# A change to a kernel

A Trainium2 kernel in Tile for eight cores. Each change is traced through the code before it is run; then its result is given, and at the end why.

## The inputs

From the reference program:

~~~python
kernel_name = 'mk_seq_preln_d1_jaxref_r4_123956'
~~~

The reference program's inputs, by name, type and shape, before any split over the cores:

~~~text
L0_attn_hidden_states: bfloat16 [2, 2048, 256]
L0_attn_Wq: bfloat16 [256, 256]
L0_attn_bq: bfloat16 [256]
L0_attn_Wqa: bfloat16 [256, 16]
L0_attn_bqa: bfloat16 [16]
L0_attn_Wk: bfloat16 [256, 256]
L0_attn_bk: bfloat16 [256]
L0_attn_Wka: bfloat16 [256, 16]
L0_attn_bka: bfloat16 [16]
L0_attn_Wt: bfloat16 [256, 256]
L0_attn_bt: bfloat16 [256]
L0_ffn_norm_weight: bfloat16 [256]
L0_ffn_router_w: bfloat16 [8, 256]
L0_ffn_sw1: bfloat16 [256, 1024]
L0_ffn_sb1: bfloat16 [1024]
L0_ffn_sw2: bfloat16 [1024, 256]
L0_ffn_sb2: bfloat16 [256]
L0_ffn_ew1: bfloat16 [8, 256, 1024]
L0_ffn_eb1: bfloat16 [8, 1024]
L0_ffn_ew2: bfloat16 [8, 1024, 256]
L0_ffn_eb2: bfloat16 [8, 256]
~~~

## The kernel

This version passes the check below.

~~~python
from contextlib import ExitStack
from concourse import mybir
from concourse.replica_groups import get_cc_xor_peer_info
import concourse.bass as bass
bf = mybir.dt.bfloat16
f32 = mybir.dt.float32
i16 = mybir.dt.int16
i32 = mybir.dt.int32
u32 = mybir.dt.uint32
ALU = mybir.AluOpType
ACT = mybir.ActivationFunctionType
AX = mybir.AxisListType
ENG = mybir.EngineType
def input_shard_spec():
    return {"L0_attn_hidden_states": ("core_a", ("core_b", "hbm"), None)}
def kernel(tc, ins, outs):
    nc = tc.nc
    out = outs[0]
    G = [list(range(8))]
    V, S, P, T = nc.vector, nc.scalar, nc.gpsimd, nc.tensor
    pid = V.partition_id()
    b4 = V.snap((pid // 4) * 4, min_val=0, max_val=4)
    b4s = S.snap((S.partition_id() // 4) * 4, min_val=0, max_val=4)
    x_in = ins["L0_attn_hidden_states"]
    def after(late, early):
        tc.add_manual_dep(late.ins, early.ins.name,
                          mybir.DependencyInfo(mybir.DependencyClass.Sync, mybir.DependencyReason.DATA), reason="pace")
    with ExitStack() as es:
        cp = es.enter_context(tc.sbuf_pool(name="const", bufs=1))
        wp = es.enter_context(tc.sbuf_pool(name="wts", bufs=1))
        sp = es.enter_context(tc.sbuf_pool(name="work", bufs=1))
        pacc = es.enter_context(tc.psum_pool(name="pacc", bufs=1))
        pmm = es.enter_context(tc.psum_pool(name="pmm", bufs=1))
        psm = es.enter_context(tc.psum_pool(name="psm", bufs=1))
        es.enter_context(tc.manual_schedule(engines={ENG.PE, ENG.SP, ENG.DVE, ENG.Activation, ENG.Pool}))
        turn = {"mm": 0, "sm": 0, "g": 0, "xga": 0}
        def ring(pool, shape, dt, name, n):
            turn[name] += 1
            return pool.tile(shape, dt, name=name, tag=f"{name}{turn[name] % n}")
        def mm(shape, dt=f32):
            return ring(pmm, shape, dt, "mm", 4)
        def sm(shape, dt=f32):
            return ring(psm, shape, dt, "sm", 2)
        def wt(name, shape):
            return wp.tile(shape, bf, name=name)
        bj = cp.tile([128, 10], f32, name="bj")
        V.memset(bj[:], 0.0)
        V.tensor_copy(bj[:, 8:9], bj[:, bass.ds(b4, 1)])
        kd = "(k p) n -> p k n"
        xb = sp.tile([128, 4, 256], bf, name="xb")
        xsrc = x_in[0].rearrange("(p a) d -> p a d", a=4)
        Wq, Wk, Wt_ = wt("Wq", [128, 2, 256]), wt("Wk", [128, 2, 256]), wt("Wt", [128, 2, 256])
        Wqa, Wka = wt("Wqa", [128, 2, 16]), wt("Wka", [128, 2, 16])
        nc.sync.dma_start(out=xb[:, 0:2], in_=xsrc[:, 0:2])
        nc.scalar.dma_start(out=Wq[:], in_=ins["L0_attn_Wq"][:, :].rearrange(kd, p=128))
        nc.sync.dma_start(out=xb[:, 2:4], in_=xsrc[:, 2:4])
        nc.scalar.dma_start(out=Wqa[:], in_=ins["L0_attn_Wqa"][:, :].rearrange(kd, p=128))
        nc.sync.dma_start(out=Wk[:], in_=ins["L0_attn_Wk"][:, :].rearrange(kd, p=128))
        vecs = wt("vecs", [128, 4, 2])
        nc.sync.dma_start(out=Wka[:], in_=ins["L0_attn_Wka"][:, :].rearrange(kd, p=128))
        for i, n in enumerate(("L0_attn_bq", "L0_attn_bk", "L0_ffn_norm_weight", "L0_attn_bt")):
            nc.sync.dma_start(out=vecs[:, i], in_=ins[n][:].rearrange("(k p) -> p k", p=128))
        nc.sync.dma_start(out=Wt_[:], in_=ins["L0_attn_Wt"][:, :].rearrange(kd, p=128))
        rw, rows = wt("rw", [8, 256]), wt("rows", [128, 256])
        P.memset(rows[:], 0.0)
        nc.sync.dma_start(out=rw[:], in_=ins["L0_ffn_router_w"][:, :])
        for i, n in enumerate(("L0_attn_bq", "L0_attn_bt")):
            nc.sync.dma_start(out=rows[i:i + 1, :], in_=ins[n][:].unsqueeze(0))
        sb1, eb1, eb2, sb2 = wt("sb1", [8, 128]), wt("eb1", [64, 128]), wt("eb2", [8, 256]), wt("sb2", [128, 256])
        sw1, sw2 = wt("sw1", [128, 2, 1024]), wt("sw2", [128, 8, 256])
        w2r = "(m p) n -> p m n"
        early = wp.tile([128, 4, 2048], bf, name="ew_early", tag="ew_early")
        ew1 = [early[:, 2 * e].rearrange("p (k n) -> p k n", k=2) for e in range(2)]
        ew2 = [early[:, 2 * e + 1].rearrange("p (m n) -> p m n", m=8) for e in range(2)]
        ew1 += [wt(f"ew1_{e}", [128, 2, 1024])[:] for e in range(2, 8)]
        ew2 += [wt(f"ew2_{e}", [128, 8, 256])[:] for e in range(2, 8)]
        def load_big(t, src, gate):
            after(nc.sync.dma_start(out=t, in_=src), gate)
        def load_expert(e, which, gate):
            if which == 1:
                load_big(ew1[e], ins["L0_ffn_ew1"][e].rearrange(kd, p=128), gate)
            else:
                load_big(ew2[e], ins["L0_ffn_ew2"][e].rearrange(w2r, m=8), gate)
        onesb = cp.tile([128, 128], bf, name="onesb")
        P.memset(onesb[:], 1.0)
        identb = cp.tile([128, 128], bf, name="identb")
        P.affine_select(out=identb[:], in_=onesb[:], compare_op=ALU.is_equal, fill=0.0, base=0,
                        pattern=[[-1, 128]], channel_multiplier=1)
        cneg = cp.tile([128, 256], bf, name="cneg")
        P.memset(cneg[:], -1.0 / 256.0)
        Cm = cp.tile([128, 2, 256], bf, name="Cm")
        P.affine_select(out=Cm[:], in_=cneg[:].unsqueeze(1).to_broadcast([128, 2, 256]), compare_op=ALU.not_equal,
                        fill=255.0 / 256.0, base=0, pattern=[[128, 2], [-1, 256]], channel_multiplier=1)
        expo = cp.tile([128, 4], f32, name="expo")
        P.memset(expo[:], -0.5)
        mone = cp.tile([128, 4], f32, name="mone")
        P.memset(mone[:], -1.0)
        onesf = cp.tile([128, 128], f32, name="onesf")
        P.memset(onesf[:], 1.0)
        warm = cp.tile([128, 1], f32, name="warm")
        S.activation(warm[:], onesb[:, 0:1], ACT.Exp)
        S.copy(bj[:, 9:10], bj[:, bass.ds(b4s, 1)])
        st = sp.tile([128, 4, 6], f32, name="st")
        mv = sp.tile([128, 4, 2], f32, name="mv")
        rs1 = sp.tile([128, 4], f32, name="rs1")
        xT = sp.tile([128, 2, 512], bf, name="xT")
        def tr_w(W):
            pt = mm([128, 2, 256], bf)
            for ki in range(2):
                for ko in range(2):
                    T.transpose(pt[:, ko, ki * 128:(ki + 1) * 128], W[:, ki, ko * 128:(ko + 1) * 128], identb[:])
            return pt
        def center(W, transposed):
            pt = mm([128, 2, 256])
            for j in range(2):
                for k in range(2):
                    if transposed:
                        T.matmul(pt[:, j], lhsT=W[:, k, j * 128:(j + 1) * 128], rhs=Cm[:, k], start=(k == 0), stop=(k == 1))
                    else:
                        T.matmul(pt[:, j], lhsT=Cm[:, k, j * 128:(j + 1) * 128], rhs=W[:, k], start=(k == 0), stop=(k == 1))
            return pt
        def wtile(name):
            return wp.tile([128, 2, 256], bf, name=name)
        def proj(Wc, a, pt):
            for k in range(2):
                T.matmul(pt[:], lhsT=xT[:, k, a * 128:(a + 1) * 128], rhs=Wc[:, k], start=(k == 0), stop=(k == 1))
        def stats(a):
            V.bn_stats(out=st[:, a], in_=xb[:, a])
            V.bn_aggr(out=mv[:, a], in_=st[:, a])
        def xT_half(h):
            pt = mm([128, 2, 256], bf)
            for a in range(2):
                for k in range(2):
                    T.transpose(pt[:, k, a * 128:(a + 1) * 128], xb[:, 2 * h + a, k * 128:(k + 1) * 128], identb[:])
            return pt
        def warm_pe(n):
            pt = mm([128, 128])
            for _ in range(n):
                T.matmul(pt[:], lhsT=onesb[:], rhs=onesb[:], start=True, stop=True)
        warm_pe(17)
        p0 = xT_half(0)
        S.copy(xT[:, :, 0:256], p0[:])
        pWqT = center(Wq, True)
        WqTc = wtile("WqTc")
        S.copy(WqTc[:], pWqT[:])
        p1 = xT_half(1)
        ve1 = sp.tile([128, 4], f32, name="ve1")
        def bn(a):
            V.bn_stats(out=st[:, a], in_=xb[:, a])
        def ag(a):
            V.bn_aggr(out=mv[:, a], in_=st[:, a])
        def rstd(h):
            sl = slice(2 * h, 2 * h + 2)
            V.tensor_scalar(out=ve1[:, sl], in0=mv[:, sl, 1], scalar1=1e-5, scalar2=None, op0=ALU.add)
            P.tensor_tensor(out=rs1[:, sl], in0=ve1[:, sl], in1=expo[:, sl], op=ALU.pow)
        bn(0)
        bn(1)
        ag(0)
        ag(1)
        bn(2)
        rstd(0)
        bn(3)
        ag(2)
        ag(3)
        rstd(1)
        V.tensor_copy(xT[:, :, 256:512], p1[:])
        hm0 = cp.tile([128, 2, 16], f32, name="hm0")
        hm = cp.tile([128, 2, 16], f32, name="hm")
        P.affine_select(out=hm0[:], in_=onesf[:, :32].rearrange("p (k h) -> p k h", k=2), compare_op=ALU.is_ge, fill=0.0, base=0,
                        pattern=[[128, 2], [-16, 16]], channel_multiplier=1)
        P.affine_select(out=hm[:], in_=hm0[:], compare_op=ALU.is_ge, fill=0.0, base=15,
                        pattern=[[-128, 2], [16, 16]], channel_multiplier=-1)
        warm_pe(3)
        pf = sm([128, 2, 16])
        for ki in range(2):
            for ko in range(2):
                T.matmul(pf[:, ki], lhsT=WqTc[:, ko, ki * 128:(ki + 1) * 128], rhs=Wqa[:, ko], start=(ko == 0), stop=(ko == 1))
        Wqq = sp.tile([128, 2, 16], bf, name="Wqq")
        V.tensor_scalar(out=Wqq[:], in0=pf[:], scalar1=0.25, scalar2=None, op0=ALU.mult)
        Wqc = wtile("Wqc")
        def center_rows(j):
            pt = mm([128, 256])
            for k in range(2):
                T.matmul(pt[:], lhsT=Cm[:, k, j * 128:(j + 1) * 128], rhs=Wq[:, k], start=(k == 0), stop=(k == 1))
            S.copy(Wqc[:, j], pt[:])
        center_rows(0)
        triu = cp.tile([128, 128], bf, name="triu")
        P.affine_select(out=triu[:], in_=onesb[:], compare_op=ALU.is_gt, fill=0.0, base=0,
                        pattern=[[1, 128]], channel_multiplier=-1)
        iot = cp.tile([128, 256], i16, name="iot")
        P.iota(iot[:], pattern=[[1, 256]], base=0, channel_multiplier=0)
        reset = cp.tile([128, 4, 9], f32, name="reset")
        P.memset(reset[:], 1.0)
        P.memset(reset[:, :, 0:1], 0.0)
        mask9 = cp.tile([128, 4, 9], bf, name="mask9")
        P.memset(mask9[:], 0.0)
        mask = mask9[:, :, 1:9]
        xt = [sp.tile([128, 2, 512], bf, name=f"xt{a}") for a in range(4)]
        for a in range(4):
            P.memset(xt[a][:, :, 256:512], 0.0)
        io8 = cp.tile([128, 8, 8], f32, name="io8")
        P.iota(io8[:], pattern=[[0, 8], [1, 8]], base=0, channel_multiplier=0, allow_small_or_imprecise_dtypes=True)
        def score_mm(LT, W):
            ps = sm([128, 4, 16])
            for a in range(4):
                for k in range(2):
                    T.matmul(ps[:, a], lhsT=LT[:, k, a * 128:(a + 1) * 128], rhs=W[:, k], start=(k == 0), stop=(k == 1))
            return ps
        def b4h(ap):
            return ap.unsqueeze(1).to_broadcast([128, 4, 16])
        def soft_max(ps, tag, fill1, fill2, fill3):
            sc = sp.tile([128, 4, 16], f32, name="sc" + tag)
            V.tensor_tensor(out=sc[:], in0=ps[:], in1=rs1[:].unsqueeze(2).to_broadcast([128, 4, 16]), op=ALU.mult)
            m16 = sp.tile([128, 16], bf, name="m16" + tag)
            V.tensor_reduce(out=m16[:], in_=sc[:].rearrange("p a h -> p h a"), axis=AX.X, op=ALU.max)
            pT = sm([16, 128], bf)
            T.transpose(pT[:], m16[:], identb[:])
            fill1()
            nm = sp.tile([16, 1], bf, name="nm" + tag)
            V.tensor_reduce(out=nm[:], in_=pT[:], axis=AX.X, op=ALU.max, negate=True)
            pa = sm([128, 2, 3, 16])
            T.matmul(pa[:, :, 2], lhsT=nm[:].to_broadcast([16, 128]), rhs=identb[:16, :16].unsqueeze(1).to_broadcast([16, 2, 16]), start=True, stop=True)
            fill2()
            d = sp.tile([128, 4, 16], f32, name="d" + tag)
            V.tensor_tensor(out=d[:], in0=sc[:], in1=b4h(pa[:, 0, 2]), op=ALU.add)
            E = sp.tile([128, 4, 16], bf, name="E" + tag)
            S.activation(E[:], d[:], ACT.Exp)
            fill3()
            return E, pa
        def pool_send(E, pa, tok, tag):
            for j in range(2):
                for a in range(4):
                    T.matmul(pa[:, j, 0], lhsT=tok[:, a, j * 128:(j + 1) * 128], rhs=E[:, a], start=(a == 0), stop=(a == 3))
            for a in range(4):
                T.matmul(pa[:, :, 1], lhsT=onesb[:], rhs=E[:, a].unsqueeze(1).to_broadcast([128, 2, 16]), start=(a == 0), stop=(a == 3))
            t = sp.tile([128, 2, 3, 16], f32, name="t" + tag)
            V.tensor_tensor(out=t[:], in0=pa[:], in1=hm[:].unsqueeze(2).to_broadcast([128, 2, 3, 16]), op=ALU.mult)
            pay = sp.tile([128, 6], f32, name="pay" + tag)
            V.tensor_reduce(out=pay[:], in_=t[:].rearrange("p k j h -> p (k j) h"), axis=AX.X, op=ALU.add)
            al = sp.tile([128, 8, 6], f32, name="al" + tag)
            with tc.collective(replica_groups=G, shared_outs=[al[:]], sems=1) as cc:
                (recv,) = cc.sems
                inc = cc.remote_dma_broadcast_einops(al[:], pay[:], remote_sem=recv, repeat="R p f -> S p R f")
                cc.wait_inc(recv, inc, acquire=[al[:]])
            return al
        def combine(al, tag):
            my = al[:, bass.ds(b4, 4), :].rearrange("p r (k j) -> p r k j", k=2)
            my_s = al[:, bass.ds(b4s, 4), :].rearrange("p r (k j) -> p r k j", k=2)
            M = sp.tile([128, 2], f32, name="M" + tag)
            first = V.tensor_reduce(out=M[:], in_=my[:, :, :, 2].rearrange("p r k -> p k r"), axis=AX.X, op=ALU.min)
            F2 = sp.tile([128, 4, 2], f32, name="F2" + tag)
            for k in range(2):
                S.activation(F2[:, :, k], my_s[:, :, k, 2], ACT.Exp, scale=-1.0, bias=M[:, k:k + 1])
            W = sp.tile([128, 4, 2, 2], f32, name="W" + tag)
            V.tensor_tensor(out=W[:], in0=my[:, :, :, 0:2], in1=F2[:].unsqueeze(3).to_broadcast([128, 4, 2, 2]), op=ALU.mult)
            R = sp.tile([128, 2, 2], f32, name="R" + tag)
            V.tensor_reduce(out=R[:], in_=W[:].rearrange("p r k j -> p k j r"), axis=AX.X, op=ALU.add)
            ri = sp.tile([128, 2], f32, name="ri" + tag)
            V.reciprocal(ri[:], R[:, :, 1])
            return R[:, :, 0], ri, first
        Qt = sp.tile([128, 4, 256], bf, name="Qt")
        Kt = sp.tile([128, 4, 256], bf, name="Kt")
        Wkc = wtile("Wkc")
        def evac_tok(eng, dst, a, pt):
            if eng is S:
                S.activation(dst[:, a], pt[:], ACT.Copy, scale=rs1[:, a:a + 1])
            else:
                V.tensor_scalar(out=dst[:, a], in0=pt[:], scalar1=rs1[:, a:a + 1], scalar2=None, op0=ALU.mult)
        ps = score_mm(xT, Wqq)
        center_rows(1)
        def tok_tile(Wc, dst, a, eng):
            pt = mm([128, 256])
            proj(Wc, a, pt)
            return lambda: evac_tok(eng, dst, a, pt)
        late = []
        def fq1():
            tok_tile(Wqc, Qt, 0, S)()
            tok_tile(Wqc, Qt, 1, S)()
        def fq2():
            late.append(tok_tile(Wqc, Qt, 2, V))
            late.append(tok_tile(Wqc, Qt, 3, S))
            late.append(center(Wk, False))
        def fq3():
            late[0]()
            late[1]()
            S.copy(Wkc[:], late[2][:])
        Eq, paq = soft_max(ps, "q", fq1, fq2, fq3)
        alq = pool_send(Eq, paq, Qt, "q")
        vecf = cp.tile([128, 4, 2], f32, name="vecf")
        V.tensor_copy(vecf[:], vecs[:])
        bqb = sp.tile([128, 2, 128], bf, name="bqb")
        btb = sp.tile([128, 2, 128], bf, name="btb")
        for k in range(2):
            P.tensor_scalar(out=bqb[:, k], in0=onesb[:], scalar1=vecf[:, 0, k:k + 1], scalar2=None, op0=ALU.mult)
            P.tensor_scalar(out=btb[:, k], in0=onesb[:], scalar1=vecf[:, 3, k:k + 1], scalar2=None, op0=ALU.mult)
        Wka25 = sp.tile([128, 2, 16], f32, name="Wka25")
        V.tensor_scalar(out=Wka25[:], in0=Wka[:], scalar1=0.25, scalar2=None, op0=ALU.mult)
        Wkab = sp.tile([128, 2, 16], f32, name="Wkab")
        V.tensor_tensor(out=Wkab[:], in0=Wka25[:], in1=vecf[:, 0].unsqueeze(2).to_broadcast([128, 2, 16]), op=ALU.mult)
        kT = sp.tile([128, 2, 512], bf, name="kT")
        pkT = []
        for j in range(2):
            pt = mm([128, 512])
            for k in range(2):
                T.matmul(pt[:], lhsT=Wkc[:, k, j * 128:(j + 1) * 128], rhs=xT[:, k], start=(k == 0), stop=(k == 1))
            pkT.append(pt)
        S.copy(kT[:, 0], pkT[0][:])
        num1, ri1, g1 = combine(alq, "q")
        S.copy(kT[:, 1], pkT[1][:])
        after(nc.sync.dma_start(out=sb1[:], in_=ins["L0_ffn_sb1"][:].rearrange("(m p) -> m p", m=8)), g1)
        after(nc.sync.dma_start(out=eb2[:], in_=ins["L0_ffn_eb2"][:, :]), g1)
        load_big(sw1[:], ins["L0_ffn_sw1"][:, :].rearrange(kd, p=128), g1)
        load_big(sw2[:], ins["L0_ffn_sw2"][:, :].rearrange(w2r, m=8), g1)
        Wa = sp.tile([128, 2, 16], bf, name="Wa")
        Wan = sp.tile([128, 2, 16], f32, name="Wan")
        V.tensor_tensor(out=Wan[:], in0=Wka25[:], in1=num1.unsqueeze(2).to_broadcast([128, 2, 16]), op=ALU.mult)
        for k in range(2):
            V.scalar_tensor_tensor(out=Wa[:, k], in0=Wan[:, k], scalar=ri1[:, k:k + 1], in1=Wkab[:, k], op0=ALU.mult, op1=ALU.add)
        for a in range(4):
            tok_tile(Wkc, Kt, a, S)()
        qT = sp.tile([128, 2, 512], bf, name="qT")
        def q_transposed(k):
            pt = mm([128, 512], bf)
            for a in range(4):
                T.transpose(pt[:, a * 128:(a + 1) * 128], Qt[:, a, k * 128:(k + 1) * 128], identb[:])
            S.activation(qT[:, k], pt[:], ACT.Identity, bias=vecf[:, 0, k:k + 1])
        warm_pe(3)
        ps = score_mm(kT, Wa)
        q_transposed(0)
        pq = sp.tile([128, 2], f32, name="pq")
        pr1 = sp.tile([128, 2], f32, name="pr1")
        V.tensor_tensor(out=pr1[:], in0=num1, in1=ri1[:], op=ALU.mult)
        bkq = sp.tile([128, 2], f32, name="bkq")
        x1p = [pacc.tile([128, 2, 256], f32, name=f"x1p{h}") for h in range(2)]
        def x1(a):
            return x1p[a % 2][:, a // 2]
        def acc_mm(a, lhsT, rhs, start=False, stop=False):
            T.matmul(x1(a), lhsT=lhsT, rhs=rhs, start=start, stop=stop, skip_group_check=True)
        q_transposed(1)
        def fk1():
            for a in (0, 1):
                acc_mm(a, identb[:], xb[:, a], start=(a < 2))
        def fk2():
            for a in (2, 3):
                acc_mm(a, identb[:], xb[:, a], start=(a < 2))
            acc_mm(0, identb[:], Qt[:, 0])
        def fk3():
            V.tensor_tensor(out=pq[:], in0=pr1[:], in1=vecf[:, 0], op=ALU.add)
            V.tensor_tensor(out=bkq[:], in0=pq[:], in1=vecf[:, 1], op=ALU.mult)
        Ek, pak = soft_max(ps, "k", fk1, fk2, fk3)
        alk = pool_send(Ek, pak, Kt, "k")
        sb1f = cp.tile([128, 8], f32, name="sb1f")
        eoS = []
        for i in range(2):
            t = sp.tile([128, 2, 512], bf, name=f"eoS{i}")
            P.memset(t[:], 0.0)
            eoS.append(t)
        WqT, WtT = wtile("WqT"), wtile("WtT")
        p = tr_w(Wt_)
        S.copy(WtT[:], p[:])
        prw = sm([128, 3, 8], bf)
        for k in range(2):
            T.transpose(prw[:, k], rw[:, k * 128:(k + 1) * 128], identb[:8, :8])
        T.transpose(prw[:, 2], sb1[:], identb[:8, :8])
        Rf = sp.tile([128, 2, 8], f32, name="Rf")
        V.tensor_tensor(out=Rf[:], in0=prw[:, 0:2], in1=vecf[:, 2].unsqueeze(2).to_broadcast([128, 2, 8]), op=ALU.mult)
        def split(dst, src):
            V.tensor_copy(dst[:, :, 0:8], src)
            V.tensor_tensor(out=dst[:, :, 8:16], in0=src, in1=dst[:, :, 0:8], op=ALU.subtract)
        RH = sp.tile([128, 2, 16], bf, name="RH")
        split(RH, Rf[:])
        S.copy(sb1f[:], prw[:, 2])
        for a in range(4):
            if a:
                acc_mm(a, identb[:], Qt[:, a])
            acc_mm(a, onesb[:], rows[:])
        p = tr_w(Wq)
        def hl_mm(dst, l0, l1, W):
            for i, (k, o) in enumerate(((0, 0), (1, 0), (0, 8), (1, 8))):
                T.matmul(dst, lhsT=(l0, l1)[k], rhs=W[:, k, o:o + 8], start=(i == 0), stop=(i == 3))
        pwr = sm([128, 2, 8])
        for j in range(2):
            hl_mm(pwr[:, j], WtT[:, 0, j * 128:(j + 1) * 128], WtT[:, 1, j * 128:(j + 1) * 128], RH)
        def s48(name):
            return sp.tile([128, 4, 8], f32, name=name)
        def s4(name):
            return sp.tile([128, 4], f32, name=name)
        def bc(ap):
            return ap.unsqueeze(2).to_broadcast([128, 4, 8])
        def be(ap):
            return ap.unsqueeze(1).to_broadcast([128, 4, 8])
        pb = sm([128, 6, 8])
        for a in range(4):
            sl = slice(a * 128, (a + 1) * 128)
            hl_mm(pb[:, a], xT[:, 0, sl], xT[:, 1, sl], RH)
        hl_mm(pb[:, 4], onesb[:], onesb[:], RH)
        hl_mm(pb[:, 5], btb[:, 0], btb[:, 1], RH)
        warm_pe(10)
        num2, ri2, g2 = combine(alk, "k")
        S.copy(WqT[:], p[:])
        load_expert(0, 1, g2)
        after(nc.sync.dma_start(out=eb1[:], in_=ins["L0_ffn_eb1"][:, :].rearrange("e (m p) -> (e m) p", m=8)), g2)
        after(nc.sync.dma_start(out=sb2[:], in_=ins["L0_ffn_sb2"][:].unsqueeze(0).to_broadcast([128, 256])), g2)
        load_expert(0, 2, g2)
        for e in range(1, 8):
            load_expert(e, 1, g2)
            load_expert(e, 2, g2)
        WtR = sp.tile([128, 2, 8], f32, name="WtR")
        S.copy(WtR[:], pwr[:])
        pr = sp.tile([128, 4, 8], f32, name="pr")
        S.activation(pr[:, 0], WtR[:, 0], ACT.Sigmoid)
        pk = sp.tile([128, 2], f32, name="pk")
        un = sp.tile([128, 2], f32, name="un")
        V.tensor_tensor(out=un[:], in0=num2, in1=pq[:], op=ALU.mult)
        for k in range(2):
            V.scalar_tensor_tensor(out=pk[:, k:k + 1], in0=un[:, k:k + 1], scalar=ri2[:, k:k + 1], in1=bkq[:, k:k + 1], op0=ALU.mult, op1=ALU.add)
        Wts = sp.tile([128, 2, 256], bf, name="Wts")
        for k in range(2):
            V.tensor_scalar(out=Wts[:, k], in0=Wt_[:, k], scalar1=pk[:, k:k + 1], scalar2=None, op0=ALU.mult)
        RHm = sp.tile([128, 2, 8], f32, name="RHm")
        for k in range(2):
            V.scalar_tensor_tensor(out=RHm[:, k], in0=WtR[:, k], scalar=pk[:, k:k + 1], in1=Rf[:, k], op0=ALU.mult, op1=ALU.add)
        RM = sp.tile([128, 2, 16], bf, name="RM")
        for a in (0, 2, 1, 3):
            for k in range(2):
                acc_mm(a, qT[:, k, a * 128:(a + 1) * 128], Wts[:, k], stop=(k == 1))
        warm_pe(11)
        st2 = sp.tile([128, 4, 6], f32, name="st2")
        mv2 = [sp.tile([128, 2, 2], f32, name=f"mv2{h}") for h in range(2)]
        ve2 = [sp.tile([128, 2], f32, name=f"ve2{h}") for h in range(2)]
        fr2 = [sp.tile([128, 2], f32, name=f"fr2{h}") for h in range(2)]
        fr, mean = s4("fr"), s4("mean")
        xc = [sp.tile([128, 256], bf, name=f"xc{a}") for a in range(4)]
        dg = [sp.tile([128, 128], bf, name=f"dg{a}") for a in range(4)]
        hh = [sp.tile([128, 256], bf, name=f"hh{a}") for a in range(4)]
        nT = [[sp.tile([128, 256], bf, name=f"nT{k}{h}") for h in range(2)] for k in range(2)]
        def bn2(a):
            V.bn_stats(out=st2[:, a], in_=x1(a))
        def ag2(a):
            V.bn_aggr(out=mv2[a % 2][:, a // 2], in_=st2[:, a])
        def var_done(h):
            V.tensor_scalar(out=ve2[h][:], in0=mv2[h][:, :, 1], scalar1=1.0 + 1e-8, scalar2=1e-13, op0=ALU.mult, op1=ALU.add)
            P.tensor_tensor(out=fr2[h][:], in0=ve2[h][:], in1=expo[:, 0:2], op=ALU.pow)
        def minus(eng, a):
            mean_a = mv2[a % 2][:, a // 2, 0:1]
            if eng is S:
                S.activation(xc[a][:], x1(a), ACT.Identity, scale=-1.0, bias=mean_a)
            else:
                V.tensor_scalar(out=xc[a][:], in0=x1(a), scalar1=mean_a, scalar2=-1.0, op0=ALU.subtract, op1=ALU.mult)
        def diag(a):
            V.tensor_scalar(out=dg[a][:], in0=identb[:], scalar1=fr2[a % 2][:, a // 2:a // 2 + 1], scalar2=-1.0, op0=ALU.mult, op1=ALU.mult)
        csb = sp.tile([128, 2, 8], f32, name="csb")
        V.tensor_copy(RM[:, :, 0:8], RHm[:])
        V.tensor_copy(csb[:], pb[:, 4:6])
        V.tensor_tensor(out=RM[:, :, 8:16], in0=RHm[:], in1=RM[:, :, 0:8], op=ALU.subtract)
        bn2(0)
        bn2(2)
        ag2(0)
        ag2(2)
        minus(S, 0)
        bn2(1)
        var_done(0)
        minus(S, 2)
        S.copy(mean[:, 0::2], mv2[0][:, :, 0])
        bn2(3)
        ag2(1)
        ag2(3)
        S.copy(mean[:, 1::2], mv2[1][:, :, 0])
        minus(S, 1)
        minus(S, 3)
        var_done(1)
        pg_ = sm([128, 3, 8])
        for j in range(2):
            hl_mm(pg_[:, j], WqT[:, 0, j * 128:(j + 1) * 128], WqT[:, 1, j * 128:(j + 1) * 128], RM)
        hl_mm(pg_[:, 2], bqb[:, 0], bqb[:, 1], RM)
        warm_pe(11)
        GM = sp.tile([128, 2, 16], bf, name="GM")
        base, lm2 = s48("base"), s48("lm2")
        V.tensor_copy(GM[:, :, 0:8], pg_[:, 0:2])
        V.tensor_tensor(out=base[:], in0=pb[:, 0:4], in1=be(csb[:, 1]), op=ALU.add)
        V.tensor_tensor(out=GM[:, :, 8:16], in0=pg_[:, 0:2], in1=GM[:, :, 0:8], op=ALU.subtract)
        diag(0)
        diag(2)
        V.tensor_tensor(out=lm2[:], in0=be(csb[:, 0]), in1=bc(mean[:]), op=ALU.mult)
        V.tensor_tensor(out=base[:], in0=base[:], in1=be(pg_[:, 2]), op=ALU.add)
        diag(1)
        diag(3)
        A_, B_ = s4("A_"), s4("B_")
        for h in range(2):
            P.tensor_copy(fr[:, h::2], fr2[h][:])
        P.tensor_tensor(out=A_[:], in0=fr[:], in1=rs1[:], op=ALU.mult)
        P.tensor_tensor(out=B_[:], in0=A_[:], in1=mv[:, :, 0], op=ALU.mult)
        for a in range(4):
            P.tensor_scalar(out=hh[a][:], in0=xc[a][:], scalar1=fr[:, a:a + 1], scalar2=-1.0, op0=ALU.mult, op1=ALU.mult)
        pl = sm([128, 5, 8])
        hl_mm(pl[:, 4], onesb[:], onesb[:], GM)
        for a in range(4):
            sl = slice(a * 128, (a + 1) * 128)
            hl_mm(pl[:, a], xT[:, 0, sl], xT[:, 1, sl], GM)
        def nT_half(h):
            pts = []
            for k in range(2):
                pt = mm([128, 2, 128])
                for i in range(2):
                    a = 2 * i + h
                    T.matmul(pt[:, i], lhsT=xc[a][:, k * 128:(k + 1) * 128], rhs=dg[a][:], start=True, stop=True)
                pts.append(pt)
            dst = [nT[k][h][:].rearrange("p (i f) -> p i f", i=2) for k in range(2)]
            V.tensor_scalar(out=dst[0], in0=pts[0][:], scalar1=vecf[:, 2, 0:1], scalar2=None, op0=ALU.mult)
            S.activation(dst[1], pts[1][:], ACT.Copy, scale=vecf[:, 2, 1:2])
        nT_half(0)
        nT_half(1)
        lg, lgm, t1 = s48("lg"), s48("lgm"), s48("t1")
        V.tensor_tensor(out=lm2[:], in0=base[:], in1=lm2[:], op=ALU.subtract)
        V.tensor_tensor(out=t1[:], in0=pl[:, 0:4], in1=bc(A_[:]), op=ALU.mult)
        V.tensor_tensor(out=lm2[:], in0=lm2[:], in1=bc(fr[:]), op=ALU.mult)
        V.tensor_tensor(out=lgm[:], in0=be(pl[:, 4]), in1=bc(B_[:]), op=ALU.mult)
        V.tensor_tensor(out=t1[:], in0=t1[:], in1=lm2[:], op=ALU.add)
        V.tensor_tensor(out=lg[:], in0=t1[:], in1=lgm[:], op=ALU.subtract)
        gsh = sp.tile([128, 8, 512], bf, name="gsh")
        ph = {}
        def shared1_half(m, h):
            if h == 0:
                ph[m] = mm([128, 2, 2, 128])
            for k in range(2):
                T.matmul(ph[m][:, h], lhsT=sw1[:, k, m * 128:(m + 1) * 128], rhs=nT[k][h][:], start=(k == 0), stop=(k == 1))
        def shared1_out(m):
            S.activation(gsh[:, m].rearrange("p (i h f) -> p h i f", i=2, h=2), ph[m][:], ACT.Relu, bias=sb1f[:, m:m + 1])
        def shared1(m):
            for h in range(2):
                shared1_half(m, h)
            shared1_out(m)
        def shared_mm(a, m):
            acc_mm(a, gsh[:, m, a * 128:(a + 1) * 128], sw2[:, m])
        for m, h in ((0, 0), (1, 0), (0, 1), (1, 1)):
            shared1_half(m, h)
        S.activation(pr[:], lg[:], ACT.Sigmoid)
        shared1_out(0)
        shared1_out(1)
        shared1(2)
        shared1(3)
        shared1(4)
        shared_mm(0, 0)
        shared_mm(0, 1)
        mx8 = s48("mx8")
        ix8 = sp.tile([128, 4, 8], u32, name="ix8")
        for a in range(4):
            V.max(out=mx8[:, a], in_=pr[:, a])
        for a in range(4):
            V.max_index(out=ix8[:, a], in_max=mx8[:, a], in_values=pr[:, a])
        oh = sp.tile([128, 4, 2, 8], f32, name="oh")
        V.tensor_tensor(out=oh[:], in0=io8[:].rearrange("p (a t) e -> p a t e", a=4),
                        in1=ix8[:, :, 0:2].unsqueeze(3).to_broadcast([128, 4, 2, 8]), op=ALU.is_equal)
        V.tensor_tensor(out=mask, in0=oh[:, :, 0], in1=oh[:, :, 1], op=ALU.add)
        before = sp.tile([128, 4, 9], bf, name="before")
        V.tensor_tensor_scan(out=before[:].rearrange("p a e -> p (a e)"), data0=reset[:].rearrange("p a e -> p (a e)"),
                             data1=mask9[:].rearrange("p a e -> p (a e)"), initial=0.0, op0=ALU.mult, op1=ALU.add)
        eb2T = sp.tile([128, 2, 8], f32, name="eb2T")
        prk = sm([128, 13, 8])
        T.matmul(prk[:, 0:4], lhsT=triu[:], rhs=mask, start=True, stop=False)
        T.matmul(prk[:, 0:4], lhsT=onesb[:], rhs=before[:, :, 0:8], start=False, stop=True)
        T.matmul(prk[:, 4:8], lhsT=onesb[:], rhs=before[:, :, 0:8], start=True, stop=True)
        for j in range(4):
            T.matmul(prk[:, 9 + j:13], lhsT=onesb[:], rhs=mask[:, 0:4 - j], start=(j == 0), stop=(j == 3), skip_group_check=True)
        shared1(5)
        pe2 = sm([128, 10, 8], bf)
        for k in range(2):
            T.transpose(pe2[:, k], eb2[:, k * 128:(k + 1) * 128], identb[:8, :8])
        T.transpose(pe2[:, 2:10], eb1[:], identb[:64, :64])
        rest = iter([(a, m) for m in range(8) for a in range(4) if (a or m > 1) and (a < 3 or m < 6)] + [(3, 6), (3, 7)])
        def fill(n):
            for _ in range(n):
                shared_mm(*next(rest))
        fill(5)
        ci = sp.tile([1, 8], i32, name="ci")
        oi = sp.tile([1, 8, 8], i32, name="oi")
        gp = sp.tile([128, 4, 2, 8], f32, name="gp")
        pos = sp.tile([128, 4, 2], f32, name="pos")
        V.tensor_tensor(out=gp[:], in0=prk[:, 0:4].unsqueeze(2).to_broadcast([128, 4, 2, 8]), in1=oh[:], op=ALU.mult)
        V.tensor_copy(oi[:, :, 2:8:2], prk[0:1, 9:12].rearrange("p a e -> p e a"))
        V.tensor_scalar(out=ci[:], in0=prk[0:1, 12], scalar1=1.0, scalar2=512.0, op0=ALU.max, op1=ALU.min)
        V.tensor_reduce(out=pos[:], in_=gp[:], axis=AX.X, op=ALU.add)
        V.tensor_copy(oi[:, :, 1:7:2], prk[0:1, 5:8].rearrange("p a e -> p e a"))
        V.tensor_copy(oi[:, :, 0:1], prk[0:1, 4:5].rearrange("p a e -> p e a"))
        why = "counts are clamped to 1..512; offsets are prefix sums of a tile's 256 picks or an expert's 512"
        def loads(ap, engines, top):
            return nc.values_load_multi_w_load_instructions(ap, engines=engines, min_val=0, max_val=top,
                                                            skip_runtime_bounds_check_because=why)[1]
        sh = {}
        def shapes(nm, eng, n_e):
            sh[nm] = [eng.shape_register(e) for e in range(8)]
            for q in range(2):
                eng.move_shape(sh[nm][4 * q:4 * q + 4], [[(1, n_e[e])] for e in range(4 * q, 4 * q + 4)])
        def dyn(nm, e, ap):
            return ap.shape_from_register(sh[nm][e])
        offs = {"V": {}, "P": {}, "S": {}}
        eng_of = {"V": ENG.DVE, "P": ENG.Pool, "S": ENG.Activation}
        def offsets(nm, e):
            n = (8 if e == 7 else 5) if nm == "V" else 7
            offs[nm][e] = loads(oi[0:1, e, 0:n], [eng_of[nm]], 384)
        pick = [[sp.tile([128, 256], bf, name=f"pick{a}{i}") for i in range(2)] for a in range(4)]
        def first_pick(eng, a):
            eng.tensor_scalar(out=pick[a][0][:], in0=iot[:], scalar1=pos[:, a, 0:1], scalar2=None, op0=ALU.is_equal)
        for a in (2, 3):
            first_pick(P, a)
        for a in range(4):
            if a < 2:
                first_pick(V, a)
            V.scalar_tensor_tensor(out=pick[a][1][:], in0=iot[:], scalar=pos[:, a, 1:2], in1=pick[a][0][:], op0=ALU.is_equal, op1=ALU.add)
            if a == 1:
                V.tensor_scalar(out=oi[:, :, 7], in0=prk[0:1, 12], scalar1=1.0, scalar2=384.0, op0=ALU.max, op1=ALU.min)
        for e in range(2):
            offsets("P", e)
        xga, gs, po = {}, {}, {}
        def seg_in(nm, e, a):
            return slice(0, 128) if a == 0 else bass.ds(offs[nm][e][2 * a], 128)
        def seg_tile(nm, e, a):
            return bass.ds(offs[nm][e][max(2 * a - 1, 0)], 128)
        def copy_in(nm, e, a):
            if a == 0:
                xga[e] = ring(sp, [128, 2, 512], bf, "xga", 3)
            (V if nm == "V" else P).tensor_copy(xga[e][:, :, seg_in(nm, e, a)], xt[a][:, :, seg_tile(nm, e, a)])
        for a in range(4):
            pg = [mm([128, 256]), (sm if a == 2 else mm)([128, 256])]
            for k in range(2):
                T.matmul(pg[k][:], lhsT=hh[a][:, k * 128:(k + 1) * 128], rhs=pick[a][1][:], start=True, stop=True)
            for k in range(2):
                if k == 0 or a < 1:
                    S.activation(xt[a][:, k, 0:256], pg[k][:], ACT.Copy, scale=vecf[:, 2, k:k + 1])
                else:
                    V.tensor_scalar(out=xt[a][:, k, 0:256], in0=pg[k][:], scalar1=vecf[:, 2, k:k + 1], scalar2=None, op0=ALU.mult)
            copy_in("P", 0, a)
            fill((3, 1, 2, 0)[a])
        shared1(6)
        shared1(7)
        fill(3)
        shapes("S", S, loads(ci[0:1, :], [ENG.Activation], 512))
        shapes("T", T, loads(ci[0:1, :], [ENG.PE], 512))
        eb1f = cp.tile([128, 8, 8], f32, name="eb1f")
        V.tensor_copy(eb1f[:], pe2[:, 2:10])
        shapes("V", V, loads(ci[0:1, :], [ENG.DVE], 512))
        V.tensor_copy(eb2T[:], pe2[:, 0:2])
        for a in range(4):
            copy_in("P", 1, a)
        den = s4("den")
        wgt = []
        Sm = [sp.tile([128, 2, 128], bf, name=f"Sm{a}") for a in range(4)]
        wsl = sp.tile([128, 4, 2], f32, name="wsl")
        def pick_weights():
            P.tensor_tensor(out=den[:], in0=mx8[:, :, 0], in1=mx8[:, :, 1], op=ALU.add)
            P.tensor_scalar(out=den[:], in0=den[:], scalar1=1e-6, scalar2=None, op0=ALU.add)
            P.tensor_tensor(out=den[:], in0=den[:], in1=mone[:], op=ALU.pow)
            wd = s4("wd")
            P.tensor_tensor(out=wd[:], in0=mx8[:, :, 0], in1=mx8[:, :, 1], op=ALU.subtract)
            for i, src in enumerate((wd[:], mx8[:, :, 1])):
                w_ = sp.tile([128, 4], bf, name=f"w{i}")
                P.tensor_tensor(out=w_[:], in0=src, in1=den[:], op=ALU.mult)
                wgt.append(w_)
        def slot_weights():
            pt = sm([128, 4, 2])
            for a in range(4):
                for j in range(2):
                    for i in range(2):
                        T.matmul(pt[:, a, j:j + 1], lhsT=pick[a][i][:, j * 128:(j + 1) * 128], rhs=wgt[i][:, a:a + 1], start=(i == 0), stop=(i == 1))
            V.tensor_copy(wsl[:], pt[:])
        def sm_block(a):
            pt = mm([128, 2, 128])
            for j in range(2):
                T.matmul(pt[:, j], lhsT=pick[a][1][:, j * 128:(j + 1) * 128], rhs=identb[:], start=True, stop=True)
            S.copy(Sm[a][:], pt[:])
        eoT = [sp.tile([128, 2, 512], bf, name=f"eoT{a}") for a in range(4)]
        def copy_out(nm, e, a):
            (V if nm == "V" else P).tensor_copy(eoT[a][:, :, seg_tile(nm, e, a)], eoS[e % 2][:, :, seg_in(nm, e, a)])
        def up(e, m):
            if m == 0:
                gs[e] = ring(sp, [128, 8, 512], bf, "g", 2)
            ph = mm([128, 512])
            for k in range(2):
                T.matmul(dyn("T", e, ph[:]), lhsT=ew1[e][:, k, m * 128:(m + 1) * 128], rhs=dyn("T", e, xga[e][:, k]), start=(k == 0), stop=(k == 1))
            if m % 2 == 0:
                S.activation(dyn("S", e, gs[e][:, m]), dyn("S", e, ph[:]), ACT.Relu, bias=eb1f[:, e, m:m + 1])
            else:
                V.tensor_scalar(out=dyn("V", e, gs[e][:, m]), in0=dyn("V", e, ph[:]), scalar1=eb1f[:, e, m:m + 1], scalar2=0.0, op0=ALU.add, op1=ALU.max)
        def down(e, ms):
            if ms[0] == 0 and e < 7:
                po[e] = [sm([128, 512]) for k in range(2)]
            for k in range(2):
                for m in ms:
                    T.matmul(dyn("T", e, po[e][k][:]), lhsT=ew2[e][:, m, k * 128:(k + 1) * 128], rhs=dyn("T", e, gs[e][:, m]), start=(m == 0), stop=(m == 7))
        def down_out(e):
            S.activation(dyn("S", e, eoS[e % 2][:, 0]), dyn("S", e, po[e][0][:]), ACT.Identity, bias=eb2T[:, 0, e:e + 1])
            V.tensor_scalar(out=dyn("V", e, eoS[e % 2][:, 1]), in0=dyn("V", e, po[e][1][:]), scalar1=eb2T[:, 1, e:e + 1], scalar2=None, op0=ALU.add)
        offsets("V", 2)
        for e in range(8):
            for m in range(8):
                if e == 7 and m == 6:
                    po[7] = [mm([128, 512]) for k in range(2)]
                    for k in range(2):
                        V.memset(po[7][k][:, bass.ds(offs["V"][7][7], 128)], 0.0)
                up(e, m)
                if e == 0 and m or e in (1, 2, 3, 4, 5) and m == 0:
                    fill(1)
                if e:
                    ms = ((), (), (), (0, 1), (2,), (3,), (4, 5), (6, 7))[m]
                    if ms:
                        down(e - 1, ms)
                if m == 0 and e + 2 < 8:
                    offsets("P", e + 2)
                if m == 4 and 2 <= e <= 5:
                    sm_block(e - 2)
                if m % 2 and e + 2 < 8:
                    copy_in("VVVP"[m // 2], e + 2, m // 2)
                if m == 3 and e + 3 < 8:
                    offsets("V", e + 3)
                if m == 5 and e == 6:
                    offsets("S", 7)
            if e == 0:
                pick_weights()
            else:
                down_out(e - 1)
                for a in range(4):
                    copy_out("P", e - 1, a)
        down(7, range(8))
        slot_weights()
        fill(2)
        of = out[:].flatten_outer_dims().rearrange("(r p a) d -> p r a d", r=8, p=128)
        order = (0, 1, 2, 3)
        obs, eo, pts = {}, {}, {}
        def last_out(a):
            S.activation(eoT[a][:, 0, seg_tile("S", 7, a)], po[7][0][:, seg_in("S", 7, a)], ACT.Identity, bias=eb2T[:, 0, 7:8])
            V.tensor_scalar(out=eoT[a][:, 1, seg_tile("V", 7, a)], in0=po[7][1][:, seg_in("V", 7, a)], scalar1=eb2T[:, 1, 7:8], scalar2=None, op0=ALU.add)
        def back(a):
            pts[a] = [(sm if a in (0, 3) else mm)([128, 256], bf) for j in range(2)]
            eo[a] = sp.tile([128, 2, 256], bf, name=f"eo{a}")
            for j in range(2):
                for k in range(2):
                    T.transpose(pts[a][j][:, k * 128:(k + 1) * 128], eoT[a][:, k, j * 128:(j + 1) * 128], identb[:])
            V.tensor_scalar(out=eo[a][:, 0], in0=pts[a][0][:], scalar1=wsl[:, a, 0:1], scalar2=None, op0=ALU.mult)
            S.activation(eo[a][:, 1], pts[a][1][:], ACT.Copy, scale=wsl[:, a, 1:2])
        def final(a):
            for j in range(2):
                acc_mm(a, Sm[a][:, j], eo[a][:, j], stop=(j == 1))
            obs[a] = sp.tile([128, 256], bf, name=f"ob{a}")
            V.tensor_tensor(out=obs[a][:], in0=x1(a), in1=sb2[:], op=ALU.add)
        turn["mm"] += 2
        last_out(0)
        last_out(1)
        back(0)
        last_out(2)
        last_out(3)
        back(1)
        for a in order:
            final(a)
            if a == 0:
                fill(2)
            if a < 2:
                back(a + 2)
        assert next(rest, None) is None
        ev = wp.tile([128, 4, 7, 256], bf, name="ev", tag="ew_early")
        parts = [(0, slice(0, 64)), (0, slice(64, 128))] + [(a, slice(0, 128)) for a in (1, 2, 3)]
        with tc.collective(replica_groups=G, shared_outs=[ev[:]], sems=5) as cc:
            for arm in tc.SwitchCoreId([ENG.Pool, ENG.SP, ENG.Activation]):
                r = arm.logical % 8
                node, first = arm.node_id_4, arm.logical % 128 - r
                if r == 0:
                    n = sum(get_cc_xor_peer_info(first + q, q, node_id_4=node).peer_dma_mask.bit_count() for q in range(1, 8))
                    cc.wait_entry_barrier(synchronizes=[ev[:]])
                    for a in order:
                        (nc.sync if a < 2 else nc.scalar).dma_start(out=of[:, 0, a], in_=obs[a][:])
                    for i, (a, ps_) in enumerate(parts):
                        cc.wait_inc(cc.sems[i], n, acquire=[ev[ps_, a]])
                        nc.sync.dma_start(out=of[ps_, 1:8, a], in_=ev[ps_, a])
                else:
                    to = get_cc_xor_peer_info(first + r, r, node_id_4=node)
                    for i, (a, ps_) in enumerate(parts):
                        cc.remote_dma(ev[ps_, a, r - 1], obs[a][ps_], remote_sem=cc.sems[i], pid=to.peer_pid,
                                      routing_id=to.peer_routing_id, dma_engine_mask=to.peer_dma_mask)
~~~

## The check

Each version is built for the chip and then run in the instruction-level simulator with its race detector on. The run must end, and the outputs must be finite and agree with the reference within bounds. A version can fail by a data race, a semaphore race, a deadlock, NaN or inf, wrong values, a read of memory that it has not written, or a refusal by the build. The simulator fills memory that was never written with NaN and refuses most reads of bytes that still belong to an earlier tile. Tile gives a tile its slot at its first write; tiles of one tag take their slots in the order in which the code first writes them, while other ready work may be reordered; a deadlock over slots is found when the kernel is built.

## Change 1, to the kernel above

~~~diff
--- before.py
+++ after.py
@@ -571,7 +571,7 @@
         def fill(n):
             for _ in range(n):
                 shared_mm(*next(rest))
-        fill(5)
+        fill(6)
         ci = sp.tile([1, 8], i32, name="ci")
         oi = sp.tile([1, 8, 8], i32, name="oi")
         gp = sp.tile([128, 4, 2, 8], f32, name="gp")
@@ -630,10 +630,10 @@
                 else:
                     V.tensor_scalar(out=xt[a][:, k, 0:256], in0=pg[k][:], scalar1=vecf[:, 2, k:k + 1], scalar2=None, op0=ALU.mult)
             copy_in("P", 0, a)
-            fill((3, 1, 2, 0)[a])
+            fill((3, 2, 1, 0)[a])
         shared1(6)
         shared1(7)
-        fill(3)
+        fill(4)
         shapes("S", S, loads(ci[0:1, :], [ENG.Activation], 512))
         shapes("T", T, loads(ci[0:1, :], [ENG.PE], 512))
         eb1f = cp.tile([128, 8, 8], f32, name="eb1f")
@@ -671,12 +671,14 @@
         eoT = [sp.tile([128, 2, 512], bf, name=f"eoT{a}") for a in range(4)]
         def copy_out(nm, e, a):
             (V if nm == "V" else P).tensor_copy(eoT[a][:, :, seg_tile(nm, e, a)], eoS[e % 2][:, :, seg_in(nm, e, a)])
-        def up(e, m):
+        def up_mm(e, m):
             if m == 0:
                 gs[e] = ring(sp, [128, 8, 512], bf, "g", 2)
             ph = mm([128, 512])
             for k in range(2):
                 T.matmul(dyn("T", e, ph[:]), lhsT=ew1[e][:, k, m * 128:(m + 1) * 128], rhs=dyn("T", e, xga[e][:, k]), start=(k == 0), stop=(k == 1))
+            return ph
+        def up_out(e, m, ph):
             if m % 2 == 0:
                 S.activation(dyn("S", e, gs[e][:, m]), dyn("S", e, ph[:]), ACT.Relu, bias=eb1f[:, e, m:m + 1])
             else:
@@ -693,12 +695,13 @@
         offsets("V", 2)
         for e in range(8):
             for m in range(8):
-                if e == 7 and m == 6:
+                ph = up_mm(e, m)
+                if e == 7 and m == 7:
                     po[7] = [mm([128, 512]) for k in range(2)]
                     for k in range(2):
                         V.memset(po[7][k][:, bass.ds(offs["V"][7][7], 128)], 0.0)
-                up(e, m)
-                if e == 0 and m or e in (1, 2, 3, 4, 5) and m == 0:
+                up_out(e, m, ph)
+                if e == 0 and m or e in (1, 2, 3) and m == 0:
                     fill(1)
                 if e:
                     ms = ((), (), (), (0, 1), (2,), (3,), (4, 5), (6, 7))[m]
@@ -729,33 +732,43 @@
         def last_out(a):
             S.activation(eoT[a][:, 0, seg_tile("S", 7, a)], po[7][0][:, seg_in("S", 7, a)], ACT.Identity, bias=eb2T[:, 0, 7:8])
             V.tensor_scalar(out=eoT[a][:, 1, seg_tile("V", 7, a)], in0=po[7][1][:, seg_in("V", 7, a)], scalar1=eb2T[:, 1, 7:8], scalar2=None, op0=ALU.add)
-        def back(a):
+        def back_mm(a):
             pts[a] = [(sm if a in (0, 3) else mm)([128, 256], bf) for j in range(2)]
-            eo[a] = sp.tile([128, 2, 256], bf, name=f"eo{a}")
             for j in range(2):
                 for k in range(2):
                     T.transpose(pts[a][j][:, k * 128:(k + 1) * 128], eoT[a][:, k, j * 128:(j + 1) * 128], identb[:])
-            V.tensor_scalar(out=eo[a][:, 0], in0=pts[a][0][:], scalar1=wsl[:, a, 0:1], scalar2=None, op0=ALU.mult)
-            S.activation(eo[a][:, 1], pts[a][1][:], ACT.Copy, scale=wsl[:, a, 1:2])
-        def final(a):
+        def back_out(a):
+            eo[a] = sp.tile([128, 2, 256], bf, name=f"eo{a}")
+            S.activation(eo[a][:, 0], pts[a][0][:], ACT.Copy, scale=wsl[:, a, 0:1])
+            V.tensor_scalar(out=eo[a][:, 1], in0=pts[a][1][:], scalar1=wsl[:, a, 1:2], scalar2=None, op0=ALU.mult)
+        def final_mm(a):
             for j in range(2):
                 acc_mm(a, Sm[a][:, j], eo[a][:, j], stop=(j == 1))
+        def final_out(a):
             obs[a] = sp.tile([128, 256], bf, name=f"ob{a}")
             V.tensor_tensor(out=obs[a][:], in0=x1(a), in1=sb2[:], op=ALU.add)
-        turn["mm"] += 2
         last_out(0)
         last_out(1)
-        back(0)
+        back_mm(0)
+        back_out(0)
         last_out(2)
+        back_mm(1)
+        final_mm(0)
+        final_out(0)
+        fill(2)
+        assert next(rest, None) is None
         last_out(3)
-        back(1)
-        for a in order:
-            final(a)
-            if a == 0:
-                fill(2)
-            if a < 2:
-                back(a + 2)
-        assert next(rest, None) is None
+        back_out(1)
+        back_mm(2)
+        final_mm(1)
+        back_out(2)
+        final_out(1)
+        back_mm(3)
+        final_mm(2)
+        back_out(3)
+        final_out(2)
+        final_mm(3)
+        final_out(3)
         ev = wp.tile([128, 4, 7, 256], bf, name="ev", tag="ew_early")
         parts = [(0, slice(0, 64)), (0, slice(64, 128))] + [(a, slice(0, 128)) for a in (1, 2, 3)]
         with tc.collective(replica_groups=G, shared_outs=[ev[:]], sems=5) as cc:
~~~

### Trace

1. The diff, in order.
 - `fill(5)` becomes `fill(6)`; `fill((3, 1, 2, 0)[a])` becomes `(3, 2, 1, 0)`; `fill(3)` becomes `fill(4)`. These touch the iterator `rest`, `gsh`, `sw2` and the banks of `x1p`.
 - `up` is split into `up_mm` and `up_out`; `po[7]` is allocated at m == 7, between the two halves. This touches the `mm` ring and the memset at `offs["V"][7][7]`.
 - Loop fills shrink from e in 1..5 to e in 1..3.
 - `back` and `final` are split; `eo[a][:, 0]` moves to ScalarE and `eo[a][:, 1]` to VectorE.
 - `turn["mm"] += 2` goes, and the tail is reordered, with the last `fill(2)` after `final_out(0)`.

2. Does the count of fills still exhaust `rest`? The comprehension has 32 pairs, less (0,0) and (0,1), less (3,6) and (3,7), which is 28; the appended two make 30. The old consumption is 5 + 6 + 3 + 7 + 5 + 2 + 2 = 30. The new one is 6 + 6 + 4 + 7 + 3 + 2 + 2 = 30, counting the unchanged `fill(2)` after `slot_weights()`. Neither a StopIteration nor the assertion can fire.

3. Does any fill now read a `gsh[:, m]` that is not written yet? `fill(6)` takes (1..3, 0) and (1..3, 1); `shared1_out(0)` and `shared1_out(1)` stand before it. The six in the pick loop take m = 2 for a = 0..3 and m = 3 for a = 0, 1; `shared1(2)` to `shared1(5)` stand before. `fill(4)` follows `shared1(7)`, after which every m is written. Closed by those lines.

4. Are all contributions to `x1(a)` in before its output is read? Before the late `fill(2)`, 28 pairs are consumed, precisely the comprehension, which with the direct `shared_mm(0, 0)` and `shared_mm(0, 1)` holds everything for a = 0, 1, 2 and for a = 3 up to m = 5. The late pair is (3,6), (3,7). `final_out(0)` before it reads only a = 0. `final_mm(3)` and `final_out(3)` come last. The sums are complete.

5. Accumulation flags: `acc_mm` sets `start` only in `fk1` and `fk2` for a < 2. The Trainium skill's PSUM page says that a `first_mm` matmul clears the bank's bits and that `last_mm` behaves as 0x0. So a `stop=True` in `final_mm(0)` or `final_mm(1)` does not disturb a = 2 or a = 3 in the same bank.

6. The `mm` ring at expert 7. Let `ph` of m = 0 get turn t. No other `mm` allocation occurs at e = 7, since `sm_block` needs e <= 5. Then m = 4, 5, 6, 7 get t+4 to t+7, and `po[7]` gets t+8 and t+9, which are the slots of m = 4 and m = 5. Would the memset, the first write, wait for a read that stands later? m = 4 was read by ScalarE and m = 5 by VectorE in `up_out` two or more trips earlier. The pending `ph` of m = 7 is in slot t+7, a different one, and its own predecessor, m = 3, was read long before. No cycle arises.

7. Is the memset still before the matmuls into `po[7]` and after its offset load? `offsets("V", 7)` runs at e = 4, m = 3, with n = 8, so index 7 exists. `down(7, range(8))` is after the loop. The tail columns from min(count, 384) for 128 are zeroed and the matmul then overwrites columns 0 to count-1 with start set. Reads `seg_in(…, 7, a)` begin at most at the count, the last pieces end inside the covered range, and the old version used these same extents in the same relative order: memset, then matmul, then read.

8. Without `turn["mm"] += 2`, where do the `back_mm` tiles land? The turn is t+9 after the loop. `back_mm(0)` uses `sm`. `back_mm(1)` gets t+10 and t+11, the slots of m = 6 and m = 7, whose readers in `up_out` are done. It is issued before `last_out(3)`, so a landing on `po[7]` would have been a cycle; it lands beside it. `back_mm(2)` gets t+12 and t+13, which are `po[7]`'s slots, and `last_out(3)`, the last reader, is printed earlier. The old skip of two existed because `po[7]` then sat at t+6 and t+7; now it sits at t+8 and t+9.

9. The `sm` ring: `po[6]` takes s, s+1; `down_out(6)` reads both after the e = 7 loop. `slot_weights` takes s+2, read by the copy to `wsl`. `back_mm(0)` takes s+3, s+4, read by `back_out(0)`. `back_mm(3)` takes s+5, s+6 after that. Every previous reader precedes the next first write.

10. Split order in the tail. PE: back 0, back 1, final 0, fill, back 2, final 1, back 3, final 2, final 3. `final_mm(a)` needs `back_out(a)`: 0 before final 0, 1 before final 1, 2 before `final_mm(2)`, 3 before `final_mm(3)`; all are printed earlier. `back_mm(a)` needs `last_out(a)`: 0, 1 before back 0; 2 before back 1; 3 before back 2. Program order therefore satisfies all data needs, and with every engine on a manual order no circular wait appears.

11. Bank conflicts: `x1p0` holds a = 0, 2 and `x1p1` holds a = 1, 3. `final_out(0)` on VectorE reads `x1p0` while the late fill writes `x1p1`. `final_mm(2)` could meet `final_out(0)`, and `final_mm(3)` could meet `final_out(1)`; the PSUM page warns that any two engines on one bank and quadrant collide. These are accesses to one tile, whose same-bank pairs across two engines are serialised with generated semaphores, whatever their columns. Also `pts[a][0]` and `pts[a][1]` are separate tiles, so ScalarE and VectorE read different banks.

12. Operands after the swap: ScalarE reads bf16 PSUM and scales by `wsl[:, a, 0:1]`, a float32 [128, 1] operand in SBUF; VectorE does the same with column 1. The PSUM page allows both engines any read dtype. Both outputs are SBUF bf16. j = 0 keeps weight column 0, j = 1 column 1. `eo[a]` is allocated in `back_out`, before `final_mm` reads it.

13. Weighing: the fill total, the ring arithmetic and the tail order all agree. The riskiest new access is `back_mm(1)` issued before `last_out(3)`; it is closed by `po[7]` being allocated after `up_mm(7, 7)`, which puts the transposes on the slots of m = 6 and m = 7. The forecast is a pass.

Verdict before the run: it passes the check (chance of passing: 91 in 100).

### Result

The version passed the check.

## Why change 1 passed

A near version deadlocked:

~~~text
concourse.bass_interp.DeadlockException: Deadlock detected!
Tile mm_1766 (needed by I-1769, InstMatmult from kernel.py::739) is waiting for a slot of tag 'mm3' of pool 'pmm' (bufs=1); all of that tag's slots are held by mm_1700.
If the tiles on a line above must be live at the same time, raise bufs= for their tag or give some of them another tag.
Core 0, ins I-1770, InstMatmult from kernel.py::739 deadlocked waiting for instruction I-1769, InstMatmult from kernel.py::739 to start in instruction I-1770
Core 0, ins I-1771, InstMatmult from kernel.py::338 deadlocked waiting for instruction I-1770, InstMatmult from kernel.py::739 to start in instruction I-1771
[cut]
~~~

From that version to this one:

~~~diff
--- before.py
+++ after.py
@@ -748,5 +748,4 @@
             obs[a] = sp.tile([128, 256], bf, name=f"ob{a}")
             V.tensor_tensor(out=obs[a][:], in0=x1(a), in1=sb2[:], op=ALU.add)
-        turn["mm"] += 2
         last_out(0)
         last_out(1)
~~~

The place most likely to break is the tail's `mm` ring, since `back_mm(1)` is now written before `last_out(3)`, the last reader of `po[7]`. Let `ph` of expert 7, m = 0 take turn t. `up_mm` runs first, so m = 7 takes t+7 and `po[7]` takes t+8 and t+9. With four tags and no skip, `back_mm(1)` takes t+10 and t+11: the slots of m = 6 and m = 7, which `up_out` has already read. `back_mm(2)` takes t+12 and t+13, the slots of `po[7]`, but it follows `last_out(3)`.

The near version differs only by `turn["mm"] += 2`. That moves `back_mm(1)` to t+12 and t+13, on `po[7]`. The message says mm_1766, needed by I-1769, waits for tag `mm3`, held by mm_1700; that is `po[7][1]` and the second pair of transposes of `back_mm(1)` (j = 1). Counted from the first `mm` call, t is 106, so t+9 and t+13 both give `mm3`, and I-1770, the last transpose, stands directly before the first `acc_mm` matmul. The slot frees only after `last_out(3)`, whose VectorE half is written after `final_out(0)`. That needs `final_mm(0)`, which stands behind `back_mm(1)` on TensorE; I-1771, its first matmul, waits on I-1770. The message gives the one slot per tag (`bufs=1`) and the tile that holds it; the code supplies the last reader and the order.

In the old kernel `po[7]` sat at t+6 and t+7, so the skip put `back(1)` on t+12 and t+13, the slots of m = 6 and m = 7; `last_out(3)` was also written before `back(1)` there, so a landing on `po[7]` would not have closed this cycle.

The trace in hindsight. Step 8 decided it: it placed `back_mm(1)` beside `po[7]` and said a landing on `po[7]` would be a cycle, which the near version's message confirms. Step 13 is incomplete where it says the risk "is closed by `po[7]` being allocated after `up_mm(7, 7)`": the near version has that same allocation and deadlocks. What closes it is that allocation together with the removal of `turn["mm"] += 2`, giving t+10 and t+11 instead of t+12 and t+13. Step 5 is wrong to name `fk2` among the places that set `start`: its `start=(a < 2)` is evaluated only for a = 2 and 3, so only `fk1` sets it; the step's conclusion stands. The other counts recount correctly: 28 + 2 = 30 pairs in `rest`, 30 consumed, 28 before the late `fill(2)`. The build settles the slot doubt, and the run's pass settles the fill and race doubts for that check; the pass in the simulator is no proof for a chip.

To carry over. When a change moves an allocation in a rotating tag ring or reorders the tail after it, recount the turns, including manual skips, and check that each reused slot's last reader is not written behind the new tile's first write on the in-order engines.
